# A change to a kernel

A Trainium2 kernel in raw Bass. Each change is traced through the code before it is run; then its result is given, and at the end why.

## The inputs

From the reference program:

~~~python
kernel_name = 'mk_xattn_ffn_d1_seqx_r8_b4ca40'
~~~

The reference program's inputs, by name, type and shape:

~~~text
x: float32 [4, 256, 256]
ctx_1024: float32 [4, 256, 128]
L0_xattn_Wq: float32 [128, 128]
L0_xattn_bq: float32 [128]
L0_xattn_Wk: float32 [128, 128]
L0_xattn_bk: float32 [128]
L0_ffn_w_gate: float32 [704, 256]
L0_ffn_w_up: float32 [704, 256]
L0_ffn_w_down: float32 [256, 704]
L0_ffn_up_reorder_index: int32 [256]
L0_ffn_down_reorder_index: int32 [704]
~~~

## The kernel

This version passes the check below. Parts that the changes do not touch are left out, as marked.

~~~python
from contextlib import ExitStack
import concourse.bass as bass
from concourse import mybir
P = 128
F32 = mybir.dt.float32
BF16 = mybir.dt.bfloat16
F32R = mybir.dt.float32r
U16 = mybir.dt.uint16
I32 = mybir.dt.int32
ALU = mybir.AluOpType
ACT = mybir.ActivationFunctionType
AX_X = mybir.AxisListType.X
FP8_MAX = 448.0
LN_EPS = 1e-5
GRID_SHIFT = 20
LEAST = 1.5 * 2.0 ** -6
EXPONENT_BITS = 0x7F80
HALF_BIT = 0x0040
WARM_UP = 6
KEEP_BUSY = 2
def build(nc, x, x_t, ctx_t, wqk, w_gate_up, w_down, down_idx, out):
    B, L, N = x.shape
    C = ctx_t.shape[0]
    I = w_gate_up.shape[0]
    LT = L // P
    NC = N // P
    T = B * LT
    KC = -(-I // P)
    fresh = [min(P, I - P * k) for k in range(KC)]
    IH = I // 2
    HB = B // 2
    POOL_ADDS = (3, 5,)
    LAST = (T - 1) % 2
    assert L == N and C == P and LT == 2 and NC == 2 and KC % 2 == 0
    def halves(ap):
        return ap.rearrange("p (h n) -> p h n", h=2)
    def part(h):
        return slice(0, KC // 2 * P) if h == 0 else slice(KC // 2 * P, I)
    def halfk(h):
        return slice(h * KC // 2, (h + 1) * KC // 2)
    def chunk(k):
        return slice(k * P + fresh[k] - P, k * P + fresh[k])
    with ExitStack() as ctx:
        def sb(name, shape, dt=F32):
            return ctx.enter_context(nc.sbuf_tensor(name, shape, dt))
        def bank(name, banks=1):
            return ctx.enter_context(nc.psum_tensor(name, [P, banks, 512], F32))
        def sem(name):
            return ctx.enter_context(nc.semaphore(name))
        wqk_sb = sb("wqk_sb", [P, 2 * P + 2])
        ctx_sb = sb("ctx_sb", [P, B * N])
        x_sb = sb("x_sb", [P, B, LT, N])
        idx_sb = sb("idx_sb", [P, KC], I32)
        wup_sb = sb("wup_sb", [P, KC, 2, N])
        wdn_sb = sb("wdn_sb", [P, NC, I])
        ident = sb("ident", [P, P])
        identb = sb("identb", [P, P], BF16)
        minus_half = sb("minus_half", [P, HB * LT])
        warm_w = sb("warm_w", [P, P])
        zero = sb("zero", [P, 1])
        warm_exp = sb("warm_exp", [P, 1])
        warm_silu = sb("warm_silu", [P, 1])
        qT = sb("qT", [P, B * N])
        kT = sb("kT", [P, B * N])
        xT = sb("xT", [P, B, NC, L])
        neg_max = sb("neg_max", [P, B, 2])
        att = sb("att", [P, B, 2, N])
        z = sb("z", [P, B, 2])
        rz = sb("rz", [P, B, 2])
        attT = sb("attT", [P, B, NC, N])
        bn1 = sb("bn1", [P, T, 6])
        mv1 = sb("mv1", [P, T, 2])
        ve1 = sb("ve1", [P, T])
        rstd1 = sb("rstd1", [P, T])
        x1 = sb("x1", [P, B, LT, N])
        bn2 = sb("bn2", [P, T, 6])
        mv2 = sb("mv2", [P, T, 2])
        ve2 = sb("ve2", [P, T])
        rstd2 = sb("rstd2", [P, T])
        xc2 = xT
        peak_x = sb("peak_x", [P, T])
        rec_x = sb("rec_x", [P, T])
        s_x = sb("s_x", [P, T])
        rowscale = sb("rowscale", [P, T])
        grid_x = sb("grid_x", [P, B, LT, N], BF16)
        sum_x = sb("sum_x", [P, B, LT, N])
        q_x = sb("q_x", [P, B, LT, N], BF16)
        qxT = sb("qxT", [P, B, NC, L])
        peak_w = sb("peak_w", [P, KC, 2])
        rec_w = sb("rec_w", [P, KC, 2])
        s_w = sb("s_w", [P, KC, 2])
        grid_w = sb("grid_w", [P, KC, 2, N], BF16)
        sum_w = sb("sum_w", [P, KC, 2, N])
        q_w = sb("q_w", [P, KC, 2, N], BF16)
        deq_w = sum_w
        w_hi = sb("w_hi", [P, NC, 2, I])
        w_lo = sb("w_lo", [P, NC, 2, I])
        peak_d = sb("peak_d", [P, NC])
        rec_d = sb("rec_d", [P, NC])
        s_d = sb("s_d", [P, NC])
        grid_d = sb("grid_d", [P, NC, I], BF16)
        sum_d = sb("sum_d", [P, NC, I])
        q_d = sb("q_d", [P, NC, I], BF16)
# ... lines 104 to 132 left out
        ctx_in = [sem(f"ctx_in{h}") for h in range(2)]
        x_in = [sem(f"x_in{b}") for b in range(B)]
        xT_in = [sem(f"xT_in{h}") for h in range(2)]
        idx_in = sem("idx_in")
        wup_in = [sem(f"wup_in{k}") for k in range(KC)]
        wdn_in = sem("wdn_in")
        out_done = sem("out_done")
        q_proj_ready = sem("q_proj_ready")
        k_proj_ready = sem("k_proj_ready")
        scores_ready = sem("scores_ready")
        attT_ready = sem("attT_ready")
        xm_ready = sem("xm_ready")
        qxT_ready = sem("qxT_ready")
        wdT_ready = sem("wdT_ready")
        wuT_ready = sem("wuT_ready")
        spread_ready = sem("spread_ready")
        gate_ready = sem("gate_ready")
        up_ready = sem("up_ready")
        tT_ready = sem("tT_ready")
        tT_last_ready = sem("tT_last_ready")
        y_ready = sem("y_ready")
        q_evac = sem("q_evac")
        k_evac = sem("k_evac")
        exp_done = sem("exp_done")
        attT_evac = sem("attT_evac")
        xc2_done = sem("xc2_done")
        scaled_x = sem("scaled_x")
        qxT_evac = sem("qxT_evac")
        scaled_d = sem("scaled_d")
        scaled_w = sem("scaled_w")
        deq_done = sem("deq_done")
        w_hi_done = sem("w_hi_done")
        wdT_evac = sem("wdT_evac")
        spread_evac = sem("spread_evac")
        silu_done = sem("silu_done")
        scaled_t = sem("scaled_t")
        scaled_last = sem("scaled_last")
        tT_last_evac = sem("tT_last_evac")
        tT_evac = sem("tT_evac")
        dve_step = sem("dve_step")
        warm_ready = sem("warm_ready")
        stats1_done = sem("stats1_done")
        max_done = sem("max_done")
        rz_done = sem("rz_done")
        x1_done = sem("x1_done")
        stats2_done = sem("stats2_done")
        peak_x_done = sem("peak_x_done")
        s_x_done = sem("s_x_done")
        grid_x_done = sem("grid_x_done")
        peak_w_done = sem("peak_w_done")
        s_w_done = sem("s_w_done")
        peak_d_done = sem("peak_d_done")
        s_d_done = sem("s_d_done")
        grid_w_done = sem("grid_w_done")
        grid_d_done = sem("grid_d_done")
        w_lo_done = sem("w_lo_done")
        t_done = sem("t_done")
        peak_t_done = sem("peak_t_done")
        s_t_done = sem("s_t_done")
        grid_t_done = sem("grid_t_done")
        y_scaled = sem("y_scaled")
        sum_last_done = sem("sum_last_done")
        pool_step = sem("pool_step")
        consts_ready = sem("consts_ready")
        rstd1_done = sem("rstd1_done")
        rowscale_done = sem("rowscale_done")
        yscale_done = sem("yscale_done")
        q_x_done = sem("q_x_done")
        q_w_done = sem("q_w_done")
        q_d_done = sem("q_d_done")
        att_done = [sem(f"att_done{b}") for b in range(B)]
        sum_w_done = [sem(f"sum_w_done{k}") for k in range(KC)]
# ... lines 205 to 212 left out
        def _(sp):
            def load_x(b):
                sp.dma_start(x_sb[:, b], x[b].rearrange("(j p) n -> p j n", p=P)).then_inc(x_in[b], 16)
            sp.dma_start(wqk_sb[:, :], wqk).then_inc(wqk_in, 16)
            sp.dma_start(ctx_sb[:, 0:HB * N], ctx_t[:, 0:HB * N]).then_inc(ctx_in[0], 16)
            load_x(3)
            sp.dma_start(idx_sb[:, :], down_idx).then_inc(idx_in, 16)
            load_x(0)
            sp.dma_start(wdn_sb[:, :, :], w_down.rearrange("(j p) i -> p j i", p=P)).then_inc(wdn_in, 16)
            load_x(2)
            sp.dma_start(ctx_sb[:, HB * N:], ctx_t[:, HB * N:]).then_inc(ctx_in[1], 16)
            load_x(1)
            sp.wait_ge(wup_in[KC - 2], 16)
            for h in range(2):
                half = slice(h * HB * NC * L, (h + 1) * HB * NC * L)
                sp.dma_start(xT[:, h * HB:(h + 1) * HB].rearrange("p b c l -> p (b c l)"), x_t[:, half])\
                    .then_inc(xT_in[h], 16)
            ov = out.rearrange("b (j p) n -> (b j) p n", p=P)
# ... lines 231 to 233 left out
            sp.wait_ge(out_done, 16 * T)
        @block.gpsimd
        def _(pool):
            steps = [0]
            at = {}
            def step(ins, name=None):
                ins.then_inc(pool_step, 1)
                steps[0] += 1
                at[name] = steps[0]
            def after(name):
                pool.wait_ge(pool_step, at[name])
            def gather(k):
                nc.gpsimd.indirect_dma_start(
                    out=wup_sb[:, k].rearrange("p a n -> p (a n)"), out_offset=None, in_=w_gate_up,
                    in_offset=bass.IndirectOffsetOnAxis(ap=idx_sb[:, k:k + 1], axis=0),
                ).then_inc(wup_in[k], 16)
            def add_eps1(h):
                four = slice(HB * LT * h, HB * LT * (h + 1))
                pool.wait_ge(stats1_done, HB * (h + 1))
                step(nc.gpsimd.tensor_scalar(ve1[:, four], mv1[:, four, 1], LN_EPS, 1.0, ALU.add, ALU.mult),
                     ("ve1", h))
            def rstd1_of(h):
                four = slice(HB * LT * h, HB * LT * (h + 1))
                after(("ve1", h))
                nc.gpsimd.tensor_tensor(rstd1[:, four], ve1[:, four], minus_half[:, :], ALU.pow)\
                    .then_inc(rstd1_done, 1)
            def add_eps2(h):
                four = slice(HB * LT * h, HB * LT * (h + 1))
                pool.wait_ge(stats2_done, HB * (h + 1))
                step(nc.gpsimd.tensor_scalar(ve2[:, four], mv2[:, four, 1], LN_EPS, FP8_MAX ** 4, ALU.add,
                                             ALU.mult), ("ve2", h))
            def rstd2_of(h):
                four = slice(HB * LT * h, HB * LT * (h + 1))
                after(("ve2", h))
                step(nc.gpsimd.tensor_tensor(rstd2[:, four], ve2[:, four], minus_half[:, :], ALU.pow), ("rstd2", h))
            def rowscale_of(b):
                pair = slice(LT * b, LT * b + LT)
                after(("rstd2", b // HB))
                pool.wait_ge(peak_x_done, b + 1)
                nc.gpsimd.tensor_tensor(rowscale[:, pair], rstd2[:, pair], peak_x[:, pair],
                                        ALU.mult).then_inc(rowscale_done, 1)
            def add_grid_x(b):
                pool.wait_ge(scaled_x, b + 1)
                pool.wait_ge(grid_x_done, b + 1)
                nc.gpsimd.tensor_tensor(sum_x[:, b], sum_x[:, b], grid_x[:, b], ALU.add).then_inc(sum_x_done[b], 1)
            def add_grid_down(j):
                pool.wait_ge(scaled_d, j + 1)
                pool.wait_ge(grid_d_done, j + 1)
                nc.gpsimd.tensor_tensor(sum_d[:, j], sum_d[:, j], grid_d[:, j], ALU.add).then_inc(sum_d_done[j], 1)
            def subtract_x(b):
                pool.wait_ge(sum_x_done[b], 1)
                nc.gpsimd.tensor_tensor(q_x[:, b], sum_x[:, b], grid_x[:, b], ALU.subtract)\
                    .then_inc(q_x_done, 1)
            def add_grid_up(k):
                pool.wait_ge(scaled_w, k + 1)
                pool.wait_ge(grid_w_done, k // 2 + 1)
                nc.gpsimd.tensor_tensor(sum_w[:, k], sum_w[:, k], grid_w[:, k], ALU.add).then_inc(sum_w_done[k], 1)
            def subtract_up(k):
                pool.wait_ge(sum_w_done[k], 1)
                nc.gpsimd.tensor_tensor(q_w[:, k], sum_w[:, k], grid_w[:, k], ALU.subtract).then_inc(q_w_done, 1)
            def subtract_down(j):
                pool.wait_ge(sum_d_done[j], 1)
                nc.gpsimd.tensor_tensor(q_d[:, j], sum_d[:, j], grid_d[:, j], ALU.subtract).then_inc(q_d_done, 1)
            def yscale_of(i):
                pool.wait_ge(peak_t_done, i + 1)
                pool.wait_ge(rowscale_done, i // LT + 1)
                nc.gpsimd.tensor_tensor(yscale[:, i:i + 1], rowscale[:, i:i + 1], peak_t[:, i:i + 1], ALU.mult)\
                    .then_inc(yscale_done, 1)
            def add_grid_t(i):
                pool.wait_ge(scaled_t, i + 1)
                pool.wait_ge(grid_t_done, i + 1)
                nc.gpsimd.tensor_tensor(sum_t[:, i % 2], sum_t[:, i % 2], grid_t[:, i % 2], ALU.add)\
                    .then_inc(sum_t_done[i], 1)
            def subtract_t(i):
                pool.wait_ge(sum_t_done[i], 1)
                if i >= 2:
                    pool.wait_ge(tT_ready, i - 1)
                nc.gpsimd.tensor_tensor(q_t[:, i % 2], sum_t[:, i % 2], grid_t[:, i % 2], ALU.subtract)\
                    .then_inc(q_t_done[i], 1)
            def subtract_last(h):
                pool.wait_ge(sum_last_done, h + 1)
                pool.wait_ge(tT_ready, T - 2)
                nc.gpsimd.tensor_tensor(q_t[:, LAST, part(h)], sum_t[:, LAST, part(h)], grid_t[:, LAST, part(h)],
                                        ALU.subtract).then_inc(q_last_done[h], 1)
            def add_residual(i):
                pool.wait_ge(y_scaled, i + 1)
                nc.gpsimd.tensor_tensor(o_sb[:, i], y_sb[:, i % 2], x1[:, i // LT, i % LT], ALU.add)\
                    .then_inc(out_ready[i], 1)
            nc.gpsimd.memset(ident[:, :], 0.0)
            step(nc.gpsimd.memset(minus_half[:, :], -0.5), "cleared")
            after("cleared")
            step(nc.gpsimd.affine_select(out=ident[:, :], in_=ident[:, :], compare_op=ALU.not_equal, fill=1.0,
                                         base=0, pattern=[[-1, P]], channel_multiplier=1), "ident")
            after("ident")
            nc.gpsimd.tensor_copy(identb[:, :], ident[:, :]).then_inc(consts_ready, 1)
            pool.wait_ge(idx_in, 16)
            gather(0)
            gather(1)
            gather(2)
            gather(3)
            gather(4)
            gather(5)
            add_eps1(0)
            rstd1_of(0)
            add_grid_down(0)
            subtract_down(0)
            add_grid_down(1)
            subtract_down(1)
            add_grid_up(0)
            add_grid_up(1)
            subtract_up(0)
            subtract_up(1)
            add_grid_up(2)
            add_eps1(1)
            add_grid_up(3)
            rstd1_of(1)
            subtract_up(2)
            subtract_up(3)
            subtract_up(4)
            add_grid_up(5)
            add_eps2(0)
            subtract_up(5)
            rstd2_of(0)
            rowscale_of(0)
            add_grid_x(0)
            subtract_x(0)
            rowscale_of(1)
            add_eps2(1)
            rstd2_of(1)
            rowscale_of(2)
            subtract_x(1)
            rowscale_of(3)
            yscale_of(0)
            add_grid_x(2)
            subtract_x(2)
            yscale_of(1)
            add_grid_x(3)
            subtract_t(0)
            subtract_x(3)
            yscale_of(2)
            subtract_t(1)
            yscale_of(3)
            subtract_t(2)
            add_grid_t(3)
            yscale_of(4)
            subtract_t(3)
            add_residual(0)
            yscale_of(5)
            add_residual(1)
            subtract_t(4)
            add_grid_t(5)
            yscale_of(6)
            subtract_t(5)
            yscale_of(7)
            subtract_t(6)
            subtract_last(0)
            add_residual(3)
            add_residual(4)
            add_residual(5)
            add_residual(6)
        @block.scalar
        def _(act):
            def evac_q(h):
                act.wait_ge(wqk_in, 16)
                act.wait_ge(q_proj_ready, h + 1)
                nc.scalar.activation(qT[:, h * HB * N:(h + 1) * HB * N], proj_ps[0], ACT.Identity,
                                     bias=wqk_sb[:, 2 * P:2 * P + 1]).then_inc(q_evac, 1)
            def evac_k(h):
                act.wait_ge(wqk_in, 16)
                act.wait_ge(k_proj_ready, h + 1)
                nc.scalar.activation(kT[:, h * HB * N:(h + 1) * HB * N], proj_ps[1], ACT.Identity,
                                     bias=wqk_sb[:, 2 * P + 1:2 * P + 2]).then_inc(k_evac, 1)
            def exps(b):
                act.wait_ge(max_done, b + 1)
                for j in range(2):
                    last = nc.scalar.activation(att[:, b, j], scores_ps[b % 2][:, j], ACT.Exp,
                                                bias=neg_max[:, b, j:j + 1], accum_out=z[:, b, j:j + 1])
                last.then_inc(exp_done, 1)
            def evac_attT(b):
                act.wait_ge(attT_ready, b + 1)
                nc.scalar.activation(attT[:, b], attT_ps, ACT.Copy).then_inc(attT_evac, 1)
            def centre_x1(b):
                act.wait_ge(stats2_done, b + 1)
                for j in range(LT):
                    i = LT * b + j
                    last = nc.scalar.activation(xc2[:, b, j], x1[:, b, j], ACT.Identity,
                                                bias=mv2[:, i, 0:1], scale=-1.0)
                last.then_inc(xc2_done, 1)
            def scale_x(b):
                act.wait_ge(xc2_done, b + 1)
                act.wait_ge(s_x_done, b + 1)
                for j in range(LT):
                    i = LT * b + j
                    last = nc.scalar.activation(sum_x[:, b, j], xc2[:, b, j], ACT.Copy, scale=s_x[:, i:i + 1])
                last.then_inc(scaled_x, 1)
            def evac_qxT(b):
                act.wait_ge(qxT_ready, b + 1)
                nc.scalar.activation(qxT[:, b].bitcast(F32R), qxT_ps, ACT.Copy, scale=-1.0).then_inc(qxT_evac, 1)
            def scale_down(j):
                act.wait_ge(s_d_done, 1)
                nc.scalar.activation(sum_d[:, j], wdn_sb[:, j], ACT.Copy, scale=s_d[:, j:j + 1])\
                    .then_inc(scaled_d, 1)
            def scale_up(k):
                act.wait_ge(s_w_done, k // 2 + 1)
                for a in range(2):
                    last = nc.scalar.activation(sum_w[:, k, a], wup_sb[:, k, a], ACT.Copy, scale=s_w[:, k, a:a + 1])
                last.then_inc(scaled_w, 1)
            def evac_down(j):
                act.wait_ge(wdT_ready, j + 1)
                nc.scalar.activation(wdnT[:, :, j * P:(j + 1) * P],
                                     wT_ps[:, 0:KC * P].rearrange("p (k n) -> p k n", k=KC), ACT.Copy)\
                    .then_inc(wdT_evac, 1)
            def dequantise(k):
                act.wait_ge(q_w_done, k + 1)
                act.wait_ge(peak_w_done, k // 2 + 1)
                for a in range(2):
                    last = nc.scalar.activation(deq_w[:, k, a], q_w[:, k, a], ACT.Copy, scale=peak_w[:, k, a:a + 1])
                last.then_inc(deq_done, 1)
            def evac_up(k):
                act.wait_ge(wuT_ready, k + 1)
                cols = slice(k * P, k * P + fresh[k])
                nc.scalar.activation(w_hi[:, :, :, cols].bitcast(F32R), wuT_ps[:, :, :, P - fresh[k]:], ACT.Copy)\
                    .then_inc(w_hi_done, 1)
            def evac_scales():
                act.wait_ge(spread_ready, 1)
                nc.scalar.activation(down_scale[:, :].rearrange("p (a n) -> p a n", a=2), spread_ps, ACT.Copy,
                                     scale=FP8_MAX ** -2).then_inc(spread_evac, 1)
            def load_silu():
                nc.scalar.activation(warm_silu[:, :], zero[:, :], ACT.Silu)
            def silu(i):
                act.wait_ge(gate_ready, i + 1)
                act.wait_ge(rowscale_done, i // LT + 1)
                if i >= 3:
                    act.wait_ge(t_done, i - 2)
                nc.scalar.activation(halves(act_g[:, i % 3]), gate_ps[:, :, 0:IH], ACT.Silu,
                                     scale=rowscale[:, i:i + 1]).then_inc(silu_done, 1)
            def scale_t(i):
                act.wait_ge(s_t_done, i + 1)
                if i >= 2:
                    act.wait_ge(q_t_done[i - 2], 1)
                dst = sum_t if i in POOL_ADDS else grid_t
                nc.scalar.activation(dst[:, i % 2], t_sb[:, i % 2], ACT.Copy, scale=s_t[:, i:i + 1])\
                    .then_inc(scaled_t, 1)
            def evac_tT(i):
                act.wait_ge(tT_ready, i + 1)
                if i >= 2:
                    act.wait_ge(y_ready, i - 1)
                nc.scalar.activation(tT[:, i % 2], tT_ps, ACT.Copy).then_inc(tT_evac, 1)
            def scale_last(h):
                act.wait_ge(s_t_done, T)
                act.wait_ge(q_t_done[T - 3], 1)
                nc.scalar.activation(grid_t[:, LAST, part(h)], t_sb[:, LAST, part(h)], ACT.Copy,
                                     scale=s_t[:, T - 1:T]).then_inc(scaled_last, 1)
            def evac_last(h):
                act.wait_ge(tT_last_ready, h + 1)
                act.wait_ge(y_ready, T - 2)
                nc.scalar.activation(tT[:, LAST, halfk(h)], tT_last_ps[h][:, halfk(h)], ACT.Copy)\
                    .then_inc(tT_last_evac, 1)
            act.wait_ge(warm_ready, 1)
            nc.scalar.activation(warm_exp[:, :], zero[:, :], ACT.Exp)
            evac_k(0)
# ... lines 495 to 499 left out
            scale_up(1)
            evac_scales()
            exps(0)
            scale_up(2)
            evac_q(1)
            scale_up(3)
            exps(1)
            evac_down(0)
            evac_attT(0)
            scale_up(4)
            scale_up(5)
            evac_down(1)
            evac_attT(1)
            dequantise(0)
            dequantise(1)
            exps(2)
            evac_up(0)
            exps(3)
            centre_x1(0)
            evac_up(1)
            dequantise(2)
            evac_attT(2)
            dequantise(3)
            evac_up(2)
            dequantise(4)
            scale_x(0)
            evac_up(3)
            dequantise(5)
            evac_attT(3)
            centre_x1(1)
            evac_up(4)
            load_silu()
            evac_qxT(0)
            evac_up(5)
            scale_x(1)
            centre_x1(2)
            centre_x1(3)
            silu(0)
            scale_x(2)
            silu(1)
            evac_qxT(1)
            scale_x(3)
            scale_t(0)
            silu(2)
            scale_t(1)
            silu(3)
            evac_qxT(2)
            evac_tT(0)
            scale_t(2)
            silu(4)
            scale_t(3)
            evac_tT(1)
            evac_qxT(3)
            silu(5)
            scale_t(4)
            silu(6)
            evac_tT(2)
            scale_t(5)
            silu(7)
            evac_tT(3)
            scale_t(6)
            evac_tT(4)
            scale_last(0)
            scale_last(1)
            evac_tT(5)
            evac_tT(6)
            evac_last(0)
            evac_last(1)
        @block.vector
        def _(dve):
            steps = [0]
            at = {}
            def step(ins, name=None):
                ins.then_inc(dve_step, 1)
                steps[0] += 1
                at[name] = steps[0]
            def after(name):
                dve.wait_ge(dve_step, at[name])
            def bn_stats(which, src, bn, b):
                for j in range(LT):
                    step(nc.vector.bn_stats(bn[:, LT * b + j], src[:, b, j]), (which, "bn", b, j))
            def bn_aggr(which, bn, mv, done, b):
                for j in range(LT):
                    after((which, "bn", b, j))
                    last = nc.vector.bn_aggr(mv[:, LT * b + j], bn[:, LT * b + j])
                last.then_inc(done, 1)
            def bn_stats1(b):
                dve.wait_ge(x_in[b], 16)
                bn_stats(1, x_sb, bn1, b)
            def bn_aggr1(b):
                bn_aggr(1, bn1, mv1, stats1_done, b)
            def bn_stats2(b):
                dve.wait_ge(x1_done, b + 1)
                bn_stats(2, x1, bn2, b)
            def bn_aggr2(b):
                bn_aggr(2, bn2, mv2, stats2_done, b)
            def score_max(b):
                dve.wait_ge(scores_ready, b + 1)
                nc.vector.tensor_reduce(neg_max[:, b], scores_ps[b % 2], AX_X, ALU.max,
                                        negate=True).then_inc(max_done, 1)
            def reciprocal_of_z(b):
                dve.wait_ge(exp_done, b + 1)
                nc.vector.reciprocal(rz[:, b], z[:, b]).then_inc(rz_done, 1)
            def normalise(b):
                dve.wait_ge(rz_done, b + 1)
                for j in range(2):
                    last = nc.vector.tensor_scalar(att[:, b, j], att[:, b, j], rz[:, b, j:j + 1], 1.0 / N,
                                                   ALU.mult, ALU.subtract)
                last.then_inc(att_done[b], 1)
            def residual(b):
                dve.wait_ge(xm_ready, b + 1)
                dve.wait_ge(rstd1_done, b // HB + 1)
                for j in range(LT):
                    i = LT * b + j
                    last = nc.vector.scalar_tensor_tensor(x1[:, b, j], xm_ps[:, j], rstd1[:, i:i + 1],
                                                          x_sb[:, b, j], ALU.mult, ALU.add)
                last.then_inc(x1_done, 1)
            def invert(peak, rec, name):
                step(nc.vector.reciprocal(rec, peak), ("rec", name))
            def scales(rec, s, done, name):
                after(("rec", name))
                nc.vector.tensor_scalar(s, rec, FP8_MAX, None, ALU.mult).then_inc(done, 1)
            def exponents(grid, v_bits, name):
                step(nc.vector.tensor_scalar(grid.bitcast(U16), v_bits, EXPONENT_BITS, HALF_BIT, ALU.bitwise_and,
                                             ALU.bitwise_or), ("bits", name))
            def floor(grid, name):
                after(("bits", name))
                return nc.vector.tensor_scalar(grid, grid, LEAST, 2.0 ** GRID_SHIFT, ALU.max, ALU.mult)
            def peak_of_x(b):
                dve.wait_ge(xc2_done, b + 1)
                nc.vector.tensor_reduce(peak_x[:, LT * b:LT * b + LT], xc2[:, b], AX_X, ALU.max,
                                        apply_absolute_value=True).then_inc(peak_x_done, 1)
            def reciprocal_x(b):
                pair = slice(LT * b, LT * b + LT)
                dve.wait_ge(peak_x_done, b + 1)
                invert(peak_x[:, pair], rec_x[:, pair], ("x", b))
            def scales_x(b):
                pair = slice(LT * b, LT * b + LT)
                scales(rec_x[:, pair], s_x[:, pair], s_x_done, ("x", b))
            def upper_halves(v):
                return v.bitcast(U16).rearrange("p (n u) -> p n u", u=2)[:, :, 1]
            def exponents_x(b):
                dve.wait_ge(scaled_x, b + 1)
                exponents(grid_x[:, b].rearrange("p j n -> p (j n)"),
                          upper_halves(sum_x[:, b].rearrange("p j n -> p (j n)")), ("x", b))
            def floor_x(b):
                floor(grid_x[:, b], ("x", b)).then_inc(grid_x_done, 1)
            def add_grid_x(b):
                dve.wait_ge(scaled_x, b + 1)
                dve.wait_ge(grid_x_done, b + 1)
                nc.vector.tensor_tensor(sum_x[:, b], sum_x[:, b], grid_x[:, b], ALU.add).then_inc(sum_x_done[b], 1)
            def peak_of_up(p):
                pair = slice(2 * p, 2 * p + 2)
                dve.wait_ge(wup_in[2 * p], 16)
                dve.wait_ge(wup_in[2 * p + 1], 16)
                nc.vector.tensor_reduce(peak_w[:, pair], wup_sb[:, pair], AX_X, ALU.max,
                                        apply_absolute_value=True).then_inc(peak_w_done, 1)
            def reciprocal_up(p):
                pair = slice(2 * p, 2 * p + 2)
                dve.wait_ge(peak_w_done, p + 1)
                invert(peak_w[:, pair], rec_w[:, pair], ("w", p))
            def scales_up(p):
                pair = slice(2 * p, 2 * p + 2)
                scales(rec_w[:, pair], s_w[:, pair], s_w_done, ("w", p))
            def exponents_up(p):
                pair = slice(2 * p, 2 * p + 2)
                dve.wait_ge(scaled_w, 2 * p + 2)
                exponents(grid_w[:, pair].rearrange("p k a n -> p (k a n)"),
                          upper_halves(sum_w[:, pair].rearrange("p k a n -> p (k a n)")), ("w", p))
            def floor_up(p):
                floor(grid_w[:, 2 * p:2 * p + 2], ("w", p)).then_inc(grid_w_done, 1)
            def add_grid_up(k):
                dve.wait_ge(scaled_w, k + 1)
                dve.wait_ge(grid_w_done, k // 2 + 1)
                nc.vector.tensor_tensor(sum_w[:, k], sum_w[:, k], grid_w[:, k], ALU.add).then_inc(sum_w_done[k], 1)
            def peak_of_down():
                dve.wait_ge(wdn_in, 16)
                nc.vector.tensor_reduce(peak_d[:, :], wdn_sb[:, :, :], AX_X, ALU.max,
                                        apply_absolute_value=True).then_inc(peak_d_done, 1)
            def reciprocal_down():
                dve.wait_ge(peak_d_done, 1)
                invert(peak_d[:, :], rec_d[:, :], "d")
            def scales_down():
                scales(rec_d[:, :], s_d[:, :], s_d_done, "d")
            def exponents_down(j):
                dve.wait_ge(scaled_d, j + 1)
                exponents(grid_d[:, j], upper_halves(sum_d[:, j]), ("d", j))
            def floor_down(j):
                floor(grid_d[:, j], ("d", j)).then_inc(grid_d_done, 1)
            def split_up(k):
                dve.wait_ge(w_hi_done, k + 1)
                cols = slice(k * P, k * P + fresh[k])
                nc.vector.tensor_tensor(w_lo[:, :, :, cols].bitcast(F32R), wuT_ps[:, :, :, P - fresh[k]:],
                                        w_hi[:, :, :, cols], ALU.subtract).then_inc(w_lo_done, 1)
            def hidden(i):
                dve.wait_ge(up_ready, i + 1)
                dve.wait_ge(silu_done, i + 1)
                if i >= 2:
                    dve.wait_ge(scaled_t, i - 1)
                    dve.wait_ge(sum_t_done[i - 2], 1)
                nc.vector.tensor_tensor(halves(t_sb[:, i % 2]), up_ps[:, :, 0:IH], halves(act_g[:, i % 3]),
                                        ALU.mult).then_inc(t_done, 1)
            def peak_of_t(i):
                dve.wait_ge(t_done, i + 1)
                nc.vector.tensor_reduce(peak_t[:, i:i + 1], t_sb[:, i % 2], AX_X, ALU.max,
                                        apply_absolute_value=True).then_inc(peak_t_done, 1)
            def reciprocal_t(i):
                dve.wait_ge(peak_t_done, i + 1)
                invert(peak_t[:, i:i + 1], rec_t[:, i:i + 1], ("t", i))
            def scales_t(i):
                col = slice(i, i + 1)
                scales(rec_t[:, col], s_t[:, col], s_t_done, ("t", i))
            def exponents_t(i):
                dve.wait_ge(scaled_t, i + 1)
                grid = grid_t[:, i % 2]
                if i in POOL_ADDS:
                    if i >= 2:
                        dve.wait_ge(q_t_done[i - 2], 1)
                    exponents(grid, upper_halves(sum_t[:, i % 2]), ("t", i))
                else:
                    exponents(grid, grid.bitcast(U16), ("t", i))
            def floor_t(i):
                floor(grid_t[:, i % 2], ("t", i)).then_inc(grid_t_done, 1)
            def add_grid_t(i):
                j, col = i % 2, slice(i, i + 1)
                dve.wait_ge(s_t_done, i + 1)
                dve.wait_ge(grid_t_done, i + 1)
                if i >= 2:
                    dve.wait_ge(q_t_done[i - 2], 1)
                nc.vector.scalar_tensor_tensor(sum_t[:, j], t_sb[:, j], s_t[:, col], grid_t[:, j], ALU.mult, ALU.add)\
                    .then_inc(sum_t_done[i], 1)
            def exponents_last(h):
                dve.wait_ge(scaled_last, h + 1)
                grid = grid_t[:, LAST, part(h)]
                exponents(grid, grid.bitcast(U16), ("last", h))
            def floor_last(h):
                step(floor(grid_t[:, LAST, part(h)], ("last", h)), ("grid_last", h))
            def add_grid_last(h):
                dve.wait_ge(s_t_done, T)
                after(("grid_last", h))
                nc.vector.scalar_tensor_tensor(sum_t[:, LAST, part(h)], t_sb[:, LAST, part(h)], s_t[:, T - 1:T],
                                               grid_t[:, LAST, part(h)], ALU.mult, ALU.add)\
                    .then_inc(sum_last_done, 1)
            def subtract_last(h):
                dve.wait_ge(sum_last_done, h + 1)
                dve.wait_ge(tT_ready, T - 2)
                nc.vector.tensor_tensor(q_t[:, LAST, part(h)], sum_t[:, LAST, part(h)], grid_t[:, LAST, part(h)],
                                        ALU.subtract).then_inc(q_last_done[h], 1)
            def scale_y(i):
                dve.wait_ge(y_ready, i + 1)
                if i == 0:
                    dve.wait_ge(spread_evac, 1)
                if i >= 2:
                    dve.wait_ge(out_ready[i - 2], 1)
                dve.wait_ge(yscale_done, i + 1)
                nc.vector.scalar_tensor_tensor(y_sb[:, i % 2], y_ps[i % 2], yscale[:, i:i + 1], down_scale[:, :],
                                               ALU.mult, ALU.mult).then_inc(y_scaled, 1)
            def add_residual(i):
                dve.wait_ge(y_scaled, i + 1)
                nc.vector.tensor_tensor(o_sb[:, i], y_sb[:, i % 2], x1[:, i // LT, i % LT], ALU.add)\
                    .then_inc(out_ready[i], 1)
            nc.vector.memset(zero[:, :], 0.0).then_inc(warm_ready, 1)
            nc.vector.memset(warm_w[:, :], 0.0).then_inc(warm_ready, 1)
            bn_stats1(0)
            bn_aggr1(0)
# ... lines 765 to 776 left out
            peak_of_up(1)
            score_max(0)
            reciprocal_up(1)
            exponents_down(1)
            scales_up(1)
            floor_down(1)
            exponents_up(0)
            reciprocal_of_z(0)
            score_max(1)
            normalise(0)
            floor_up(0)
            peak_of_up(2)
            exponents_up(1)
            reciprocal_up(2)
            reciprocal_of_z(1)
            scales_up(2)
            normalise(1)
            floor_up(1)
            bn_stats1(3)
            score_max(2)
            exponents_up(2)
            score_max(3)
            floor_up(2)
            bn_aggr1(3)
            add_grid_up(4)
            residual(0)
            bn_stats2(0)
            reciprocal_of_z(2)
            bn_aggr2(0)
            split_up(0)
            normalise(2)
            reciprocal_of_z(3)
            residual(1)
            peak_of_x(0)
            split_up(1)
            normalise(3)
            bn_stats2(1)
            reciprocal_x(0)
            bn_aggr2(1)
            scales_x(0)
            split_up(2)
            residual(2)
            exponents_x(0)
            split_up(3)
            floor_x(0)
            bn_stats2(2)
            bn_aggr2(2)
            peak_of_x(1)
            split_up(4)
            reciprocal_x(1)
            residual(3)
            scales_x(1)
            bn_stats2(3)
            split_up(5)
            bn_aggr2(3)
            exponents_x(1)
            floor_x(1)
            peak_of_x(2)
            add_grid_x(1)
            reciprocal_x(2)
            peak_of_x(3)
            scales_x(2)
            hidden(0)
            reciprocal_x(3)
            peak_of_t(0)
            exponents_x(2)
            reciprocal_t(0)
            scales_x(3)
            floor_x(2)
            scales_t(0)
            hidden(1)
            exponents_x(3)
            peak_of_t(1)
            exponents_t(0)
            reciprocal_t(1)
            floor_t(0)
            scales_t(1)
            floor_x(3)
            add_grid_t(0)
            exponents_t(1)
            hidden(2)
# ... lines 858 to 913 left out
        def _(pe):
            def project_q(h):
                pe.wait_ge(wqk_in, 16)
                pe.wait_ge(ctx_in[h], 16)
                if h:
                    pe.wait_ge(q_evac, h)
                nc.tensor.matmul(proj_ps[0], wqk_sb[:, 0:P], ctx_sb[:, h * HB * N:(h + 1) * HB * N],
                                 start=True, stop=True).then_inc(q_proj_ready, 1)
            def project_k(h):
                pe.wait_ge(wqk_in, 16)
                pe.wait_ge(ctx_in[h], 16)
                if h:
                    pe.wait_ge(k_evac, h)
                nc.tensor.matmul(proj_ps[1], wqk_sb[:, P:2 * P], ctx_sb[:, h * HB * N:(h + 1) * HB * N],
                                 start=True, stop=True).then_inc(k_proj_ready, 1)
            def scores(b):
                pe.wait_ge(q_evac, b // HB + 1)
                pe.wait_ge(k_evac, b // HB + 1)
                if b >= 2:
                    pe.wait_ge(exp_done, b - 1)
                for j in range(2):
                    last = nc.tensor.matmul(scores_ps[b % 2][:, j], qT[:, b * N + j * P:b * N + (j + 1) * P],
                                            kT[:, b * N:(b + 1) * N], start=True, stop=True)
                last.then_inc(scores_ready, 1)
            def transpose_att(b):
                pe.wait_ge(consts_ready, 1)
                pe.wait_ge(att_done[b], 1)
                if b:
                    pe.wait_ge(attT_evac, b)
                for c in range(NC):
                    for j in range(2):
                        last = nc.tensor.transpose(attT_ps[:, c, j * P:(j + 1) * P], att[:, b, j, c * P:(c + 1) * P],
                                                   ident[:, :])
                last.then_inc(attT_ready, 1)
            def attend(b):
                pe.wait_ge(xT_in[b // HB], 16)
                pe.wait_ge(attT_evac, b + 1)
                if b:
                    pe.wait_ge(x1_done, b)
                for j in range(LT):
                    for c in range(NC):
                        last = nc.tensor.matmul(xm_ps[:, j], xT[:, b, c, j * P:(j + 1) * P], attT[:, b, c],
                                                start=(c == 0), stop=(c == NC - 1))
                last.then_inc(xm_ready, 1)
            def transpose_qx(b):
                pe.wait_ge(q_x_done, b + 1)
                if b:
                    pe.wait_ge(qxT_evac, b)
                for c in range(NC):
                    for j in range(LT):
                        last = nc.tensor.transpose(qxT_ps[:, c, j * P:(j + 1) * P],
                                                   q_x[:, b, j, c * P:(c + 1) * P], identb[:, :])
                last.then_inc(qxT_ready, 1)
            def transpose_down(j):
                pe.wait_ge(q_d_done, j + 1)
                if j:
                    pe.wait_ge(wdT_evac, j)
                else:
                    pe.wait_ge(q_evac, 2)
                for k in range(KC):
                    last = nc.tensor.transpose(wT_ps[:, k * P:(k + 1) * P], q_d[:, j, chunk(k)], identb[:, :])
                last.then_inc(wdT_ready, 1)
            def transpose_up(k):
                pe.wait_ge(deq_done, k + 1)
                if k == 0:
                    pe.wait_ge(wdT_evac, NC)
                else:
                    pe.wait_ge(w_lo_done, k)
                for c in range(NC):
                    for a in range(2):
                        last = nc.tensor.transpose(wuT_ps[:, c, a], deq_w[:, k, a, c * P:(c + 1) * P], ident[:, :])
                last.then_inc(wuT_ready, 1)
            def spread():
                pe.wait_ge(consts_ready, 1)
                pe.wait_ge(peak_d_done, 1)
                pe.wait_ge(k_evac, 2)
                for a in range(2):
                    last = nc.tensor.matmul(spread_ps[:, a], peak_d[:, a:a + 1].to_broadcast([P, P]), ident[:, :],
                                            start=True, stop=True)
                last.then_inc(spread_ready, 1)
            def product(i, ps, a):
                b, j = i // LT, i % LT
                for h in range(2):
                    for c in range(NC):
                        for w in (w_hi, w_lo):
                            last = nc.tensor.matmul(ps[:, h, 0:IH], qxT[:, b, c, j * P:(j + 1) * P].bitcast(F32R),
                                                    w[:, c, a, h * IH:(h + 1) * IH].bitcast(F32R),
                                                    start=(c == 0 and w is w_hi), stop=(c == NC - 1 and w is w_lo))
                return last
            def gates(i):
                pe.wait_ge(qxT_evac, i // LT + 1)
                if i:
                    pe.wait_ge(silu_done, i)
                else:
                    pe.wait_ge(w_lo_done, KC)
                    pe.wait_ge(exp_done, B)
                product(i, gate_ps, 0).then_inc(gate_ready, 1)
            def ups(i):
                pe.wait_ge(qxT_evac, i // LT + 1)
                if i:
                    pe.wait_ge(t_done, i)
                else:
                    pe.wait_ge(w_lo_done, KC)
                    pe.wait_ge(attT_evac, B)
                product(i, up_ps, 1).then_inc(up_ready, 1)
            def transpose_t(i):
                pe.wait_ge(q_t_done[i], 1)
                if i == 0:
                    pe.wait_ge(spread_evac, 1)
                else:
                    pe.wait_ge(tT_evac, i)
                for k in range(KC):
                    last = nc.tensor.transpose(tT_ps[:, k], q_t[:, i % 2, chunk(k)], identb[:, :])
                last.then_inc(tT_ready, 1)
# ... lines 1028 to 1040 left out
            def transpose_last(h):
                pe.wait_ge(q_last_done[h], 1)
                if h == 0:
                    pe.wait_ge(tT_evac, T - 1)
                else:
                    pe.wait_ge(qxT_evac, B)
                for k in range(h * KC // 2, (h + 1) * KC // 2):
                    last = nc.tensor.transpose(tT_last_ps[h][:, k], q_t[:, LAST, chunk(k)], identb[:, :])
                last.then_inc(tT_last_ready, 1)
            def down_last(h):
                pe.wait_ge(tT_last_evac, h + 1)
                pe.wait_ge(y_scaled, T - 2)
                for k in range(h * KC // 2, (h + 1) * KC // 2):
                    last = nc.tensor.matmul(y_ps[LAST], tT[P - fresh[k]:, LAST, k], wdnT[P - fresh[k]:, k],
                                            start=(k == 0), stop=(k == KC - 1))
                if h == 1:
                    last.then_inc(y_ready, 1)
            def keep_busy(n):
                if n == 0:
                    pe.wait_ge(silu_done, T)
                for _ in range(KEEP_BUSY):
                    nc.tensor.matmul(gate_ps[:, 0, 0:P], warm_w[:, :], warm_w[:, :], start=True, stop=True)
# ... lines 1063 to 1136 left out
_INPUTS = ("x", "x_t", "ctx_t", "wqk", "w_gate_up", "w_down", "down_idx")
def kernel(x, ctx_1024, L0_xattn_Wq, L0_xattn_bq, L0_xattn_Wk, L0_xattn_bk, L0_ffn_w_gate, L0_ffn_w_up,
# ... lines 1139 to 1148 left out
    arrays = {
# ... lines 1150 to 1152 left out
        "wqk": np.concatenate([np.asarray(L0_xattn_Wq).T, np.asarray(L0_xattn_Wk).T,
                               np.asarray(L0_xattn_bq)[:, None], np.asarray(L0_xattn_bk)[:, None]], axis=1),
        "w_gate_up": np.concatenate([np.asarray(L0_ffn_w_gate), np.asarray(L0_ffn_w_up)], axis=1),
        "w_down": np.ascontiguousarray(L0_ffn_w_down),
# ... lines 1157 to 1159 left out
    aps = [nc.dram_tensor(f"{n}_dram", arrays[n].shape, mybir.dt.from_np(arrays[n].dtype),
                          kind="ExternalInput").ap() for n in _INPUTS]
    out = nc.dram_tensor("out_dram", arrays["x"].shape, F32, kind="ExternalOutput").ap()
# ... lines 1163 to 1166 left out
~~~

## The check

Each version is built for the chip and then run in the instruction-level simulator with its race detector on. The run must end, and the outputs must be finite and agree with the reference within bounds. A version can fail by a data race, a semaphore race, a deadlock, NaN or inf, wrong values, a read of memory that it has not written, or a refusal by the build. The simulator fills memory that was never written with NaN and refuses most reads of bytes that still belong to an earlier tile.

## Change 1, to the kernel above

~~~diff
--- before.py
+++ after.py
@@ -73,8 +73,10 @@
         ve1 = sb("ve1", [P, T])
         rstd1 = sb("rstd1", [P, T])
         x1 = sb("x1", [P, B, LT, N])
-        bn2 = sb("bn2", [P, T, 6])
-        mv2 = sb("mv2", [P, T, 2])
+        total2 = sb("total2", [P, T])
+        mean2 = sb("mean2", [P, T])
+        squares = sb("squares", [P, T, N], BF16)
+        var2 = sb("var2", [P, T])
         ve2 = sb("ve2", [P, T])
         rstd2 = sb("rstd2", [P, T])
         xc2 = xT
@@ -156,6 +158,7 @@
         exp_done = sem("exp_done")
         attT_evac = sem("attT_evac")
         xc2_done = sem("xc2_done")
+        var2_done = sem("var2_done")
         scaled_x = sem("scaled_x")
         qxT_evac = sem("qxT_evac")
         scaled_d = sem("scaled_d")
@@ -175,7 +178,7 @@
         max_done = sem("max_done")
         rz_done = sem("rz_done")
         x1_done = sem("x1_done")
-        stats2_done = sem("stats2_done")
+        mean2_done = sem("mean2_done")
         peak_x_done = sem("peak_x_done")
         s_x_done = sem("s_x_done")
         grid_x_done = sem("grid_x_done")
@@ -259,8 +262,8 @@
                     .then_inc(rstd1_done, 1)
             def add_eps2(h):
                 four = slice(HB * LT * h, HB * LT * (h + 1))
-                pool.wait_ge(stats2_done, HB * (h + 1))
-                step(nc.gpsimd.tensor_scalar(ve2[:, four], mv2[:, four, 1], LN_EPS, FP8_MAX ** 4, ALU.add,
+                pool.wait_ge(var2_done, HB * (h + 1))
+                step(nc.gpsimd.tensor_scalar(ve2[:, four], var2[:, four], N * LN_EPS, FP8_MAX ** 4 / N, ALU.add,
                                              ALU.mult), ("ve2", h))
             def rstd2_of(h):
                 four = slice(HB * LT * h, HB * LT * (h + 1))
@@ -413,12 +416,19 @@
                 act.wait_ge(attT_ready, b + 1)
                 nc.scalar.activation(attT[:, b], attT_ps, ACT.Copy).then_inc(attT_evac, 1)
             def centre_x1(b):
-                act.wait_ge(stats2_done, b + 1)
+                act.wait_ge(mean2_done, b + 1)
                 for j in range(LT):
                     i = LT * b + j
                     last = nc.scalar.activation(xc2[:, b, j], x1[:, b, j], ACT.Identity,
-                                                bias=mv2[:, i, 0:1], scale=-1.0)
+                                                bias=mean2[:, i:i + 1], scale=-1.0)
                 last.then_inc(xc2_done, 1)
+            def square_x(b):
+                act.wait_ge(xc2_done, b + 1)
+                for j in range(LT):
+                    i = LT * b + j
+                    last = nc.scalar.activation(squares[:, i], xc2[:, b, j], ACT.Square,
+                                                accum_out=var2[:, i:i + 1])
+                last.then_inc(var2_done, 1)
             def scale_x(b):
                 act.wait_ge(xc2_done, b + 1)
                 act.wait_ge(s_x_done, b + 1)
@@ -523,17 +533,21 @@
             evac_up(2)
             dequantise(4)
             scale_x(0)
+            square_x(0)
             evac_up(3)
             dequantise(5)
             evac_attT(3)
             centre_x1(1)
             evac_up(4)
+            square_x(1)
             load_silu()
             evac_qxT(0)
             evac_up(5)
             scale_x(1)
             centre_x1(2)
             centre_x1(3)
+            square_x(2)
+            square_x(3)
             silu(0)
             scale_x(2)
             silu(1)
@@ -588,11 +602,11 @@
                 bn_stats(1, x_sb, bn1, b)
             def bn_aggr1(b):
                 bn_aggr(1, bn1, mv1, stats1_done, b)
-            def bn_stats2(b):
+            def mean_of_x1(b):
+                pair = slice(LT * b, LT * b + LT)
                 dve.wait_ge(x1_done, b + 1)
-                bn_stats(2, x1, bn2, b)
-            def bn_aggr2(b):
-                bn_aggr(2, bn2, mv2, stats2_done, b)
+                nc.vector.tensor_scalar(mean2[:, pair], total2[:, pair], 1.0 / N, None, ALU.mult)\
+                    .then_inc(mean2_done, 1)
             def score_max(b):
                 dve.wait_ge(scores_ready, b + 1)
                 nc.vector.tensor_reduce(neg_max[:, b], scores_ps[b % 2], AX_X, ALU.max,
@@ -612,7 +626,8 @@
                 for j in range(LT):
                     i = LT * b + j
                     last = nc.vector.scalar_tensor_tensor(x1[:, b, j], xm_ps[:, j], rstd1[:, i:i + 1],
-                                                          x_sb[:, b, j], ALU.mult, ALU.add)
+                                                          x_sb[:, b, j], ALU.mult, ALU.add,
+                                                          accum_out=total2[:, i:i + 1])
                 last.then_inc(x1_done, 1)
             def invert(peak, rec, name):
                 step(nc.vector.reciprocal(rec, peak), ("rec", name))
@@ -800,35 +815,31 @@
             bn_aggr1(3)
             add_grid_up(4)
             residual(0)
-            bn_stats2(0)
+            mean_of_x1(0)
             reciprocal_of_z(2)
-            bn_aggr2(0)
             split_up(0)
             normalise(2)
             reciprocal_of_z(3)
             residual(1)
+            mean_of_x1(1)
             peak_of_x(0)
             split_up(1)
             normalise(3)
-            bn_stats2(1)
             reciprocal_x(0)
-            bn_aggr2(1)
             scales_x(0)
             split_up(2)
             residual(2)
+            mean_of_x1(2)
             exponents_x(0)
             split_up(3)
             floor_x(0)
-            bn_stats2(2)
-            bn_aggr2(2)
             peak_of_x(1)
             split_up(4)
             reciprocal_x(1)
             residual(3)
+            mean_of_x1(3)
             scales_x(1)
-            bn_stats2(3)
             split_up(5)
-            bn_aggr2(3)
             exponents_x(1)
             floor_x(1)
             peak_of_x(2)
~~~

### Trace

1. The diff, hunk by hunk.
- Buffers: `bn2` and `mv2` go. `total2`, `mean2` and `var2` ([P, T] F32) and `squares` ([P, T, N] BF16) arrive.
- Semaphores: `var2_done` is added; `stats2_done` becomes `mean2_done`.
- Pool: `add_eps2(h)` waits on `var2_done` and reads `var2` with constants `N * LN_EPS` and `FP8_MAX ** 4 / N`.
- ACT functions: `centre_x1` waits on `mean2_done` and takes its bias from `mean2`. New `square_x(b)` writes `squares` and accumulates into `var2`.
- ACT order: `square_x(0)` after `scale_x(0)`, `square_x(1)` after `evac_up(4)`, `square_x(2)` and `square_x(3)` after `centre_x1(3)`.
- DVE functions: `bn_stats2` and `bn_aggr2` become `mean_of_x1(b)`; `residual` gains `accum_out=total2`.
- DVE order: `mean_of_x1(b)` follows each `residual(b)`; the eight old calls go.

2. Sizes. B = 4 by the `load_x(3)` and `exps(3)` calls, T = 8, LT = 2, N = 256, HB = 2, KC = 6. `squares` takes 8 * 256 * 2 = 4096 bytes per partition and the small tensors 96 bytes. Removed are 8*6*4 + 8*2*4 = 256 bytes. The net growth is about 4 KiB. The total cannot be formed because some allocations are left out.

3. Arithmetic of the variance. Does the new scale equal the old one? The old form was (var + eps) * FP8_MAX^4. The new form is (sumsq + N*eps) * FP8_MAX^4 / N, with sumsq = N * var. They agree. The sign flip of `scale=-1.0` vanishes in the square. The mean is `total2 / N`, with `total2` the row sum of `x1` along 256 columns. The BF16 output `squares` does not degrade the sum: the Trainium skill's page "ScalarE activation tables: per-element evaluation and per-set limits" says the accumulator output adds the fp32 results along the free dimension.

4. `total2` before its reader. Who writes it? `residual(b)` writes columns 2b and 2b+1, and the second instruction carries `.then_inc(x1_done, 1)`. `mean_of_x1(b)` opens with `dve.wait_ge(x1_done, b + 1)`. For b = 0 the wait is 1, for b = 3 it is 4, and each `residual` adds one. The j = 0 instruction precedes j = 1 on a queue the Trainium skill gives as strict FIFO, so both columns are covered by that wait.

5. `mean2` before its reader. `mean_of_x1(b)` increments `mean2_done` once, and `centre_x1(b)` waits for `b + 1`. The bias `mean2[:, i:i + 1]` is a [P, 1] SBUF operand in F32. Overwriting `xT` through `xc2` still follows `attend(b)`: `mean2_done` follows `x1_done`, which follows `xm_ready`. Closed by `act.wait_ge(mean2_done, b + 1)`.

6. `xc2` for `square_x(b)`. The wait is `act.wait_ge(xc2_done, b + 1)`. `square_x(0)` comes after `centre_x1(0)`, `square_x(1)` after `centre_x1(1)`, and the last two after both of theirs, so ACT does not wait on its own future here. Each `squares[:, i]` is written once, and the `var2` columns are disjoint.

7. Pool's wait, first trip. `add_eps2(0)` runs `pool.wait_ge(var2_done, HB * (h + 1))`, which is `var2_done >= 2`. Increments come only from `square_x(b)`, one each, on ACT in order 0, 1, 2, 3. So the value 2 needs `square_x(1)` complete. Previously the value 2 came from the second `bn_aggr2` on DVE. Does moving the source to ACT close a loop?

8. What precedes `square_x(1)` on ACT? The printed order is `scale_x(0)`, `square_x(0)`, `evac_up(3)`, `dequantise(5)`, `evac_attT(3)`, `centre_x1(1)`, `evac_up(4)`, `square_x(1)`. `dequantise(5)` opens with `act.wait_ge(q_w_done, k + 1)`, that is `q_w_done >= 6`. A wait on the ACT stream holds everything behind it, including `square_x(1)`.

9. Who raises `q_w_done`? Only Pool's `subtract_up(k)` has `.then_inc(q_w_done, 1)`; the DVE block defines `add_grid_up` but no `subtract_up`. Pool calls `subtract_up` for k = 0, 1, 2, 3, 4, 5, six in all, so the value 6 needs `subtract_up(5)`. Its place in Pool's fully printed sequence is:
`subtract_up(4)`, `add_grid_up(5)`, `add_eps2(0)`, `subtract_up(5)`.
So before `subtract_up(5)` Pool has to pass `var2_done >= 2`.

10. The cycle, with values. Pool stands in `add_eps2(0)` with `q_w_done` = 5 and wants `var2_done` = 2. ACT can reach `square_x(0)`, giving `var2_done` = 1, then `evac_up(3)`, then stops at `dequantise(5)` wanting `q_w_done` = 6. `square_x(1)` is behind that stop; `subtract_up(5)` is behind Pool's stop. Can DVE or PE break it? Neither increments `var2_done` or `q_w_done` in any printed function, and the left-out call lists of those engines have no function for it. The five left-out lines at the head of ACT's list come before `scale_up(1)`. They cannot supply the count, since `square_x` appears only where the diff adds it.

11. Was the old order free of this? The second `bn_aggr2` needs `residual(1)` and the DVE work printed ahead of it. That includes `split_up(1)`, which needs `evac_up(1)` and hence `dequantise(1)`, not `dequantise(5)`. So the old wait did not reach back to `subtract_up(5)`, and the loop is new.

12. Remaining places. `add_eps2(1)` wants 4, from `square_x(2)` and `square_x(3)`, ahead of `silu(0)`. ACT passes `scale_x(1)` before them, which needs `s_x_done` 2 from DVE and no Pool variance. `rowscale_of` comes later on Pool and feeds `silu`. No second loop appears there.

13. Weighing. The dataflow of `total2`, `mean2`, `squares` and `var2` is ordered, and the formula is right. The mutual wait of steps 8 to 10 rests on two fixed instruction streams and does not depend on timing. The forecast is that the run stops with Pool at `var2_done >= 2` and ACT at `q_w_done >= 6`. The lesser doubt is whether the builder accepts `accum_out` on `scalar_tensor_tensor`; no printed line speaks against it.

Verdict before the run: it deadlocks (chance of passing: 2 in 100).

### Result

The version deadlocked.

~~~text
DeadlockException: Deadlock detected!
simulate(): machine quiescent with 11 timeline(s) still parked — deadlock:
  Core 0: PL waits for ACT, ACT waits for PL.
  Core 0: PL is stuck at I-154 (TensorScalarPtr, kernel.py:266): var2_done (Sem137) is 1 and must be >= 2. ACT I-369 (Activation, kernel.py:429) would add 1, but comes 8 instructions after I-357, where ACT is stuck; 2 more instructions would add to it.
  Core 0: ACT is stuck at I-357 (EventSemaphore, just before kernel.py:460): q_w_done (Sem180) is 5 and must be >= 6. PL I-156 (TensorTensor, kernel.py:296) would add 1, but comes 1 instruction after I-154, where PL is stuck.
  Core 0: SP is stuck at I-65 (DMACopy, kernel.py:236): out_ready0 (Sem192) is 0 and must be >= 1. PL I-221 (TensorTensor, kernel.py:323) would add 1, but comes 41 instructions after I-154, where PL is stuck.
  Core 0: DVE is stuck at I-631 (TensorReduce, kernel.py:645): xc2_done (Sem136) is 1 and must be >= 2. ACT I-364 (Activation, kernel.py:422) would add 1, but comes 5 instructions after I-357, where ACT is stuck; 2
~~~

## Trying a fix

Steps 7 to 10 found it: PL I-154 holds at `var2_done` 1 of 2, ahead of I-156, `subtract_up(5)`; ACT I-357 holds at `q_w_done` 5 of 6, ahead of I-369 in `square_x(1)`. Pool must issue `subtract_up(5)` first; ACT's order can stay.

~~~diff
--- before.py
+++ after.py
@@ -355,6 +355,6 @@
             subtract_up(4)
             add_grid_up(5)
+            subtract_up(5)
             add_eps2(0)
-            subtract_up(5)
             rstd2_of(0)
             rowscale_of(0)
~~~

`subtract_up(5)` needs only `sum_w_done[5]`, so `q_w_done` reaches 6, ACT passes `dequantise(5)` and `square_x(1)` brings `var2_done` to 2. `rstd2_of(0)` still follows `add_eps2(0)`. Nothing printed ahead of `square_x(1)` needs Pool's later work, and `square_x(3)` needs only `subtract_x(0)` through `evac_qxT(0)`. The left-out PE order, the 4 KiB growth and `accum_out` on `scalar_tensor_tensor` remain small risks, the last seemingly accepted by the build already. Chance of passing: 90 in 100.

The patched version passed the check.

The pass confirms that the swapped calls free both streams and that no second fault follows in the simulator; the patched version was not run on a chip. It cures the fault and keeps the whole change, giving up only `add_eps2(0)` ahead of `subtract_up(5)`. "Pool must issue `subtract_up(5)` first" is too strong: `centre_x1(1)` and `square_x(1)` ahead of `dequantise(5)` would also break this loop (not run).

## Why change 1 failed

The deciding rule comes from the code and the message: each engine issues its own stream in order, so a wait holds every later increment on that engine. Before the change `stats2_done`, raised on DVE by `bn_aggr2(1)`, kept Pool's wait clear of `dequantise(5)`. A chip would very likely hang too (not run): the Trainium skill's page "Debugging Trainium Hangs" gives unsatisfiable semaphore waits as a usual cause.

The trace in hindsight. Steps 7 to 10 decided it. Step 12 is false where, weighing `add_eps2(1)`, it says "`rowscale_of` comes later on Pool": `rowscale_of(0)` and `rowscale_of(1)` stand before `add_eps2(1)`, and only 2 and 3 follow it. Its finding of no second loop is unharmed, as the patched version's pass bears out: the `evac_qxT(0)` ahead of `square_x(2)` needs `subtract_x(0)`, which precedes `add_eps2(1)`. Step 10 spoke for left-out PE and DVE lines; the message lists adders on ACT and Pool for the two counts. Step 13's doubt about `accum_out` on `scalar_tensor_tensor` is settled by the patched version, which was built and gave values within bounds.

To carry over. When a change moves a semaphore's increment to another engine, list every wait ahead of the new increment on that engine and check that none needs, directly or through waits on other engines, an increment placed after the old waiter on its own engine.
